# Decoder layer: low-rank attention, decayed recurrence, feed-forward with interpolated weights

A Trainium2 kernel in Tile, and a series of changes to it. Each change is traced through the code, then its result is given.

The kernel walks 2048 tokens in four groups of 512: an attention loop over `steps` (`g`, `bb`, `quad`), then a feed-forward loop over `b`. `Ordered` keeps each engine's instructions in program order, and Tile adds the waits between engines and the slot waits. Side work runs as generators: `fill` advances the head of `units` and calls `slot()` on every odd trip, and `slot()` advances every chain in `chains` by one step. Tiles share tagged slots, among them six "row" tiles in SBUF and four "mm" and four "big" banks in PSUM. The feed-forward weights are cubic interpolations, so `ffn_plan` replaces long runs of them by four nodes per segment, and the device combines raw rows, moments and segment sums.

## The inputs

The reference program's inputs, by name, type and shape:

~~~text
x: float32 [8, 256, 512]
ctx_2048: float32 [8, 256, 512]
L0_attn_Wq: float32 [512, 512]
L0_attn_Wk: float32 [512, 512]
L0_attn_Wv: float32 [512, 512]
L0_attn_Wo: float32 [512, 512]
L0_attn_Wdown: float32 [32, 32]
L0_attn_Wup: float32 [32, 32]
L0_xattn_decay: float32 [1, 16, 1]
L0_ffn_gate_cp: float32 [8134]
L0_ffn_up_cp: float32 [8134]
L0_ffn_down_cp: float32 [8134]
~~~

## The kernel

This version passes the check below.

~~~python
from contextlib import ExitStack
import numpy as np
import concourse.bass as bass
import concourse.tile as tile
from concourse import mybir
from concourse.masks import make_identity
from concourse._compat import with_exitstack
F32 = mybir.dt.float32
U32 = mybir.dt.uint32
AF = mybir.ActivationFunctionType
ALU = mybir.AluOpType
AX = mybir.AxisListType
PSUM = bass.MemoryType.PSUM
P = 128
B, T, D = 8, 256, 512
NH, DH = 16, 32
NT = B * T
DC = D // P
INTER = 2048
NCTRL = INTER * D * 10 // 1289
EPS = 1e-5
GT = 512
NG = NT // GT
TC = GT // P
ND = 4
NTILE = INTER // P
NSUM = 8
NSEG = 4
ROT = 244
WIN = 11
STEP, SPAN = 8, 129
RAW = 4 * WIN
K2 = 64
CH = 64
BASE = (
    (0, 0, 0, 0),
    (1, 1, 2, 1),
    (3, 3, 4, 4),
    (5, 5, 6, 6),
    (7, 7, 8, 8),
    (9, 9, 10, 9),
    (12, 11, 12, 11),
    (13, 13, 13, 13),
)
ALONE = (1070, 1135, 1477, 2003, 2025, 2047)
F32_MAX = float(np.finfo(np.float32).max)
def ffn_plan():
    n = INTER * D
    t = np.linspace(0.0, NCTRL - 1.0, n, dtype=np.float64)
    step = (NCTRL - 1.0) / (n - 1.0)
    period = (n - 1.0) / (NCTRL - 1.0)
    piece = np.clip(np.floor(t).astype(np.int64), 0, NCTRL - 2)
    first = (-(float(INTER) * np.arange(D))) % period
    first[first == 0] = period
    order = np.roll(np.argsort(first, kind="stable"), -ROT)
    outs, bounds = [], []
    exact = np.full(INTER, -1)
    for d in range(ND):
        rows = order[d * P : (d + 1) * P]
        lead = first[rows[0]]
        at = first[rows] + np.where(first[rows] < lead - 1e-9, period, 0.0)
        wins = []
        for j in range(-1, 18):
            b = np.clip(np.ceil(at + period * j - 1e-9).astype(int), 0, INTER)
            if b.max() > 0 and b.min() < INTER:
                wins.append((b.min(), b.max()))
                exact[b.min() : b.max()] = d
        outs.append(rows)
        bounds.append(wins)
    copies, perm = [], []
    for d in range(ND):
        todo = sorted(int(h) for h in outs[d])
        runs = []
        for r in range(26):
            m = [h for h in todo if h % 26 == r]
            while m:
                c = 1
                while c < len(m) and m[c] == m[0] + 26 * c:
                    c += 1
                runs.append((m[0], c))
                m = m[c:]
        runs.sort(key=lambda x: (x[1], x[0] // 26, x[0]))
        while runs:
            h0, c = runs.pop(0)
            best = []
            for nxt in [x for x in runs if x[1] == c]:
                dr, chain = nxt[0] - h0, [nxt]
                while (h0 + dr * (len(chain) + 1), c) in runs:
                    chain.append((h0 + dr * (len(chain) + 1), c))
                if len(chain) > len(best):
                    best = chain
            for x in best:
                runs.remove(x)
            dr = best[0][0] - h0 if best else 0
            copies.append((len(perm), h0, len(best) + 1, dr, c))
            for a in range(len(best) + 1):
                perm += [h0 + dr * a + 26 * m for m in range(c)]
        outs[d] = np.array(perm[d * P :])
    kg = piece.reshape(INTER, D)
    knots = [np.flatnonzero(np.diff(kg[i])) + 1 for i in range(INTER)]
    lows = [min(max(STEP * t - 1, 0), SPAN - WIN) for t in range(NTILE)]
    lows = [[a + SPAN * s for s in range(4)] for a in lows]
    may = [[t for t in range(NTILE) if all(any(a <= b <= a + WIN for a in lows[t]) for b in k)] for k in knots]
    segs = []
    for wins in bounds:
        edges = [0] + [x for w in wins for x in w] + [INTER]
        segs.append([(edges[2 * s], edges[2 * s + 1]) for s in range(len(wins) + 1)])
    seg_of = [
        np.array([next(s for s, (a, b) in enumerate(segs[d] + [(0, INTER)]) if a <= i < b) for i in range(INTER)])
        for d in range(ND)
    ]
    def covers(u, d):
        return range(BASE[u][d], BASE[u][d] + NSEG - (u == 0))
    def sums_for(i, d):
        if i in ALONE:
            return [0]
        return [u for u in range(NSUM) if all(e == d or seg_of[e][i] in covers(u, e) for e in range(ND))]
    room = P // ND // NSUM
    held = {(t, d, u): [] for t in range(NTILE) for d in range(ND) for u in range(NSUM)}
    choices = [
        [(t, d, u) for t in may[i] for d in ((exact[i],) if exact[i] >= 0 else range(ND)) for u in sums_for(i, d)]
        for i in range(INTER)
    ]
    def place(i, seen):
        for k in choices[i]:
            if k in seen:
                continue
            seen.add(k)
            if len(held[k]) < room:
                held[k].append(i)
                return True
            for other in list(held[k]):
                if any(k2 not in seen for k2 in choices[other]):
                    held[k].remove(other)
                    if place(other, seen):
                        held[k].append(i)
                        return True
                    held[k].append(other)
        return False
    for i in sorted(range(INTER), key=lambda i: len(choices[i])):
        assert place(i, set())
    def nodes(a, b):
        x = np.arange(a, b, dtype=np.float64)
        if b - a <= 4:
            at = np.concatenate([x, np.full(4 - len(x), float(a))])
            return at, np.eye(max(len(x), 1), 4)[: len(x)]
        at = (a + b - 1) / 2.0 - (b - 1 - a) / 2.0 * np.cos(np.pi * (np.arange(4) + 0.5) / 4)
        f = np.ones((len(x), 4))
        for k in range(4):
            for m in range(4):
                if m != k:
                    f[:, k] *= (x - at[m]) / (at[k] - at[m])
        return at, f
    def taps(sample, k):
        f = sample * step - k
        b = np.stack(
            [
                -0.5 * f + f**2 - 0.5 * f**3,
                1.0 - 2.5 * f**2 + 1.5 * f**3,
                0.5 * f + 2.0 * f**2 - 1.5 * f**3,
                -0.5 * f**2 + 0.5 * f**3,
            ]
        )
        return b, np.stack([np.clip(k + a, 0, NCTRL - 1) for a in (-1, 0, 1, 2)])
    parts = [
        np.array([sorted(held[t, d, u])[m] for d in range(ND) for m in range(room) for u in range(NSUM)])
        for t in range(NTILE)
    ]
    up_b = np.zeros((4, P, INTER // 2))
    up_i = np.zeros((4, P, INTER // 2), np.int64)
    mom = np.zeros((P, DC, 2, 64))
    for t in range(NTILE):
        places = [(np.arange(WIN)[:, None] + np.array(lows[t], dtype=np.float64)).reshape(-1)]
        inside = []
        edges = [0] + [x for a in lows[t] for x in (a, min(a + WIN, D))] + [D]
        for s in range(5):
            a, b = edges[2 * s], edges[2 * s + 1]
            inside.append(min(a, D - 1))
            at = np.full(4, float(inside[-1]))
            if b > a:
                at, f = nodes(a, b)
                for c in (s - 1, s):
                    lo, hi = max(a, c * P), min(b, (c + 1) * P)
                    if 0 <= c < DC and lo < hi:
                        mom[lo - c * P : hi - c * P, c, s - c, t :: NTILE] = f[lo - a : hi - a]
                assert a >= (s - 1) * P and b <= (s + 1) * P
            places.append(at)
        places = np.concatenate(places)
        rows = parts[t][None, :]
        within = np.concatenate([np.minimum(places[:RAW], D - 1).astype(int), np.repeat(inside, 4)])[:, None]
        b, i = taps(rows * D + places[:, None], piece[rows * D + within])
        b = b * (places < D)[None, :, None]
        at = slice(t % 2 * K2, (t % 2 + 1) * K2), slice(t // 2 * P, (t // 2 + 1) * P)
        up_b[:, at[0], at[1]], up_i[:, at[0], at[1]] = b, i
    fact = [[nodes(a, b) if b > a else (np.full(4, float(min(a, INTER - 1))), None) for a, b in s] for s in segs]
    dn_b = np.zeros((4, P, (NTILE + ND) * P))
    dn_i = np.zeros((4, P, (NTILE + ND) * P), np.int64)
    sums = np.zeros((P, NTILE, K2))
    alone = {}
    for t in range(NTILE):
        rows = parts[t]
        for d in range(ND):
            q = slice(d * 32, (d + 1) * 32)
            sample = outs[d][None, :] * INTER + rows[q, None]
            dn_b[:, q, t * P : (t + 1) * P], dn_i[:, q, t * P : (t + 1) * P] = taps(sample, piece[sample])
        for p, i in enumerate(rows):
            u = p % NSUM
            r = t % NSUM + NSUM * (p // NSUM)
            for d in range(ND):
                if d == p // 32:
                    continue
                s = seg_of[d][i]
                if i in ALONE:
                    free = [s for s in range(NSEG) if s not in covers(0, d) or segs[d][s][0] == segs[d][s][1]]
                    taken = alone.setdefault(d, [])
                    taken.append(i)
                    x = free[(len(taken) - 1) // 4] * 4 + (len(taken) - 1) % 4
                    sums[r, t // NSUM * NSUM + u, x * ND + d] = 1.0
                else:
                    x = (s - BASE[u][d]) * 4 + np.arange(4)
                    sums[r, t // NSUM * NSUM + u, x * ND + d] = fact[d][s][1][i - segs[d][s][0]]
    for u in range(NSUM):
        for d in range(ND):
            col = slice((NTILE + d) * P, (NTILE + d + 1) * P)
            for s in range(NSEG):
                a, b = segs[d][BASE[u][d] + s]
                at, inner = fact[d][BASE[u][d] + s][0], np.full(4, min(a, INTER - 1))
                if u == 0 and (s not in covers(0, d) or a == b):
                    at, inner = np.zeros(4), np.zeros(4, np.int64)
                    for k in range(min(4, len(alone[d]))):
                        at[k] = inner[k] = alone[d].pop(0)
                r = ((u % 2 * 16 + s * 4 + np.arange(4)) * 4 + u // 2)[:, None]
                c = np.arange(col.start, col.stop)[None, :]
                inner = piece[outs[d][None, :] * INTER + inner[:, None]]
                dn_b[:, r, c], dn_i[:, r, c] = taps(outs[d][None, :] * INTER + at[:, None], inner)
    assert not any(alone.values())
    return lows, mom, up_b, up_i, dn_b, dn_i, sums, copies, perm
def chunked(*parts):
    return np.ascontiguousarray(np.stack([a.reshape(4, P, -1, CH).transpose(2, 1, 0, 3) for a in parts], 2))
def blocks(a):
    o = np.zeros((P, P), np.float32)
    for j in range(0, P, DH):
        o[j : j + DH, j : j + DH] = a
    return o
class Ordered:
    class Engine:
        def __init__(self, tc, engine):
            self.tc, self.engine = tc, engine
        def __getattr__(self, name):
            f = getattr(self.engine, name)
            return lambda *a, **k: self.tc.keep_in_program_order(f(*a, **k))
    def __init__(self, tc):
        for name in ("tensor", "vector", "scalar", "gpsimd", "sync"):
            setattr(self, name, self.Engine(tc, getattr(tc.nc, name)))
@with_exitstack
def decoder_kernel(ctx: ExitStack, tc: tile.TileContext, x, xT, ctxT, wq, wkT, wvT, woT, wdownT, wup, decay, up_taps, down_taps, mom_f, sum_f, out, plan):
    nc = tc.nc
    scale = 1.0 / float(np.sqrt(DH))
    lows, copies = plan
    const = ctx.enter_context(tc.tile_pool(name="const", bufs=1, side="left"))
    small = ctx.enter_context(tc.tile_pool(name="small", bufs=4, side="left"))
    rows = ctx.enter_context(tc.tile_pool(name="rows", bufs=6, side="left"))
    ps_big = ctx.enter_context(tc.tile_pool(name="ps_big", bufs=4, space=PSUM))
    ps_mm = ctx.enter_context(tc.tile_pool(name="ps_mm", bufs=4, space=PSUM))
    ident = const.tile([P, P], F32, name="ident")
    make_identity(nc, ident)
    neghalf = const.tile([P, 4], F32, name="neghalf")
    nc.gpsimd.memset(neghalf, -0.5)
    x2 = const.tile([P, NT // P, D], F32, name="x2")
    wg = const.tile([P, INTER // 2], F32, name="wg")
    wu = const.tile([P, INTER // 2], F32, name="wu")
    wd = const.tile([P, (NTILE + ND) * P], F32, name="wd")
    done = ExitStack()
    last = done.enter_context(tc.tile_pool(name="last", bufs=1, side="right"))
    mid = ExitStack()
    att = mid.enter_context(tc.tile_pool(name="att", bufs=1, side="right"))
    first = ExitStack()
    early = first.enter_context(tc.tile_pool(name="early", bufs=1, side="right"))
    nc = Ordered(tc)
    units, chains = [], []
    def slot():
        for c in list(chains):
            if next(c, c) is c:
                chains.remove(c)
    def fill(n):
        for i in range(n):
            if units:
                next(units[0][1])
                units[0][2] -= 1
                if not units[0][2]:
                    units.pop(0)
            if i % 2:
                slot()
                some_taps()
    def norm_plain(h, s, o, other=None):
        nm = small.tile([P, 1], F32, tag="nm", name="nm")
        nc.vector.tensor_scalar(nm, s, -1.0 / D, None, ALU.mult)
        yield
        ss = small.tile([P, 1], F32, tag="ss", name="ss")
        nc.scalar.activation(o if other is None else other, h, AF.Square, bias=nm, accum_out=ss)
        yield
        va = small.tile([P, 1], F32, tag="va", name="va")
        nc.gpsimd.tensor_scalar(va, ss, 1.0 / D, EPS, ALU.mult, ALU.add)
        rs = small.tile([P, 1], F32, tag="rs", name="rs")
        nc.gpsimd.tensor_tensor(rs, va, neghalf[:, 0:1], ALU.pow)
        yield
        nc.vector.tensor_scalar(o, h, nm, rs, ALU.add, ALU.mult)
    def norm_wide(h, s, o):
        nm = small.tile([P, 1], F32, tag="nm", name="nm")
        nc.vector.tensor_scalar(nm, s, -1.0 / D, None, ALU.mult)
        mx = small.tile([P, 1], F32, tag="mx", name="mx")
        nc.vector.tensor_reduce(mx, h, AX.X, ALU.max, apply_absolute_value=True)
        yield
        nc.vector.tensor_scalar(mx, mx, 1.0, None, ALU.max)
        c = small.tile([P, 1], F32, tag="c", name="c")
        nc.vector.reciprocal(c, mx)
        nmc = small.tile([P, 1], F32, tag="nmc", name="nmc")
        nc.vector.tensor_tensor(nmc, nm, c, ALU.mult)
        ce = small.tile([P, 1], F32, tag="ce", name="ce")
        nc.vector.tensor_scalar(ce, c, c, EPS, ALU.mult, ALU.mult)
        t = small.tile([P, 1], F32, tag="t", name="t")
        nc.vector.tensor_scalar(t, mx, 2.0**-70, None, ALU.mult)
        yield
        ss = small.tile([P, 1], F32, tag="ss", name="ss")
        nc.scalar.activation(o, h, AF.Square, bias=nmc, scale=c, accum_out=ss)
        yield
        va = small.tile([P, 1], F32, tag="va", name="va")
        nc.vector.tensor_scalar(va, ss, 1.0 / D, ce, ALU.mult, ALU.add)
        rs = small.tile([P, 1], F32, tag="rs", name="rs")
        nc.gpsimd.tensor_tensor(rs, va, neghalf[:, 0:1], ALU.pow)
        tt = small.tile([P, 1], F32, tag="tt", name="tt")
        nc.vector.tensor_scalar(tt, t, t, ss, ALU.mult, ALU.mult)
        ok = small.tile([P, 1], F32, tag="ok", name="ok")
        nc.vector.tensor_scalar(ok, tt, F32_MAX * 2.0**-140, c, ALU.is_le, ALU.mult)
        yield
        rc = small.tile([P, 1], F32, tag="rc", name="rc")
        nc.vector.tensor_tensor(rc, rs, ok, ALU.mult)
        nc.vector.tensor_scalar(o, h, nm, rc, ALU.add, ALU.mult)
    folded, qkvs, rs, sums, xs, yTs = {}, {}, {}, {}, {}, {}
    def taps():
        todo = [(up_taps, s, (wg, wu)) for s in range(INTER // 2 // CH)]
        todo += [(down_taps, s, (wd,)) for s in range(wd.shape[1] // CH)]
        loaded = []
        for at in range(len(todo) + 1):
            if at < len(todo):
                src, s, ws = todo[at]
                c = att.tile([P, 3, 4, CH], F32, tag="taps", name="taps", bufs=2)
                nc.sync.dma_start(out=c[:, : len(ws) + 1], in_=src[s])
                loaded.append(c)
            if at:
                _, s, ws = todo[at - 1]
                c = loaded.pop(0)
                for j, w in enumerate(ws):
                    c4 = c[:, j + 1]
                    nc.gpsimd.tensor_tensor(c4, c4, c[:, 0], ALU.mult)
                    nc.gpsimd.tensor_tensor(c4[:, 0:2, :], c4[:, 0:2, :], c4[:, 2:4, :], ALU.add)
                    nc.gpsimd.tensor_tensor(w[:, s * CH : (s + 1) * CH], c4[:, 0, :], c4[:, 1, :], ALU.add)
            yield
    def some_taps():
        made[0] += 0.62
        while made[0] >= 1:
            made[0] -= 1
            next(weights, None)
    weights, made = taps(), [0]
    def group_tiles(g):
        pool, tag = (att, "odd") if g % 2 else (early, "even")
        return [pool.tile([P, DC, GT], F32, tag=f"{n}_{tag}", name=f"{n}_g") for n in "qkv"]
    def load_x(g):
        xT_g = early.tile([P, DC, GT], F32, tag="xT", name="xT_g")
        nc.sync.dma_start(out=xT_g, in_=xT[:, g * GT : (g + 1) * GT].rearrange("(c p) t -> p c t", p=P))
        return xT_g
    def evict_qkv(g, name, m, ps):
        o = qkvs[g]["qkv".index(name)][:, m, :]
        if name == "q":
            nc.scalar.mul(o, ps, scale)
        elif name == "k":
            nc.vector.tensor_copy(o, ps)
        else:
            nc.scalar.copy(o, ps)
    def project(g, name, m, xT_g):
        ps = ps_mm.tile([P, GT], F32, tag="mm", name=f"ps_{name}")
        for c in range(DC):
            if name == "v":
                lhsT, rhs = xT_g[:, c, m * P : (m + 1) * P], folded[name][:, c, :]
            else:
                lhsT, rhs = folded[name][:, c, m * P : (m + 1) * P], xT_g[:, c, :]
            nc.tensor.matmul(ps, lhsT=lhsT, rhs=rhs, start=(c == 0), stop=(c == DC - 1))
            if c < DC - 1:
                yield
        evict_qkv(g, name, m, ps)
        yield
    def projections(g, xT_g):
        qkvs[g] = group_tiles(g)
        return [[name, project(g, name, m, xT_g), DC] for name in "qkv" for m in range(DC)]
    def recur(n):
        r = last.tile([P, DC, T], F32, tag="r", name="r", bufs=2)
        nc.sync.dma_start(out=r, in_=ctxT[:, n * T : (n + 1) * T].rearrange("(c p) t -> p c t", p=P))
        rs[n] = r
        yield
        yield
        nc.gpsimd.tensor_tensor(r, r, r, ALU.mult)
        yield
        yield
        for ch in range(DC):
            nc.vector.tensor_tensor_scan(
                r[:, ch, :], dec[:, ch : ch + 1].to_broadcast([P, T]), r[:, ch, :], 0.0, ALU.mult, ALU.add
            )
            yield
    def scores(s):
        g, bb, quad = steps[s]
        qT, kT, _ = qkvs[g]
        t0 = bb * T
        sc = [ps_big.tile([P, 2, T], F32, tag="big", name="sc") for _ in range(4)]
        for qc in range(2):
            for j in range(4):
                at = slice(j * DH, (j + 1) * DH)
                nc.tensor.matmul(
                    sc[j][:, qc, :],
                    lhsT=qT[at, quad, t0 + qc * P : t0 + (qc + 1) * P],
                    rhs=kT[at, quad, t0 : t0 + T],
                    start=True,
                    stop=True,
                )
        return sc
    def exponentials(s, j, sc):
        g, bb, quad = steps[s]
        n = g * 2 + bb
        if n not in sums:
            sums[n] = small.tile([P, 2, NH], F32, tag="sums", name="sums")
        h = quad * 4 + j
        nmax = small.tile([P, 2], F32, tag="nmax", name="nmax")
        nc.vector.tensor_reduce(nmax, sc, AX.X, ALU.max, negate=True)
        e = att.tile([P, 2, T], F32, tag="e", name="e", bufs=6)
        for qc in range(2):
            nc.scalar.activation(
                e[:, qc, :], sc[:, qc, :], AF.Exp, bias=nmax[:, qc : qc + 1], accum_out=sums[n][:, qc, h : h + 1]
            )
        return e
    def transposed(e):
        tr = ps_mm.tile([P, 2, T], F32, tag="mm", name="tr_e")
        for kc in range(2):
            for qc in range(2):
                nc.tensor.transpose(tr[:, kc, qc * P : (qc + 1) * P], e[:, qc, kc * P : (kc + 1) * P], ident)
        return tr
    def evicted(tr, copy):
        eT = att.tile([P, 2, T], F32, tag="eT", name="eT", bufs=4)
        copy(eT, tr)
        return eT
    def weighted(s, eTs, av):
        g, bb, quad = steps[s]
        v_g = qkvs[g][2]
        for kc in range(2):
            for j in range(4):
                h = quad * 4 + j
                nc.tensor.matmul(
                    av[j * DH : (j + 1) * DH, quad % 2, :],
                    lhsT=v_g[:, bb * 2 + kc, h * DH : (h + 1) * DH],
                    rhs=eTs[j][:, kc, :],
                    start=(kc == 0),
                    stop=(kc == 1),
                )
    def load_rows(n):
        xs[n] = []
        for qc in range(2):
            x_t = rows.tile([P, D], F32, tag="row", name="x_t")
            r0 = (n * 2 + qc) * P
            nc.sync.dma_start(out=x_t, in_=x[r0 : r0 + P, :])
            xs[n].append(x_t)
    def output(n, qc):
        ps = ps_mm.tile([P, D], F32, tag="mm", name="ps_o")
        for c in range(DC):
            nc.tensor.matmul(
                ps,
                lhsT=yTs[n][c // 2][:, c % 2, qc * P : (qc + 1) * P],
                rhs=w_o[:, c, :],
                start=(c == 0),
                stop=(c == DC - 1),
            )
            if c < DC - 1:
                yield
        h1 = rows.tile([P, D], F32, tag="row", name="h1")
        s1 = small.tile([P, 1], F32, tag="s1", name="s1")
        nc.vector.scalar_tensor_tensor(h1, ps, 1.0, xs[n][qc], ALU.mult, ALU.add, accum_out=s1)
        chains.append(norms(n, qc, h1, s1))
        yield
    def norms(n, qc, h1, s1):
        x1 = rows.tile([P, D], F32, tag="row", name="x1")
        yield from norm_plain(h1, s1, x1)
        tr = ps_mm.tile([P, D], F32, tag="mm", name="tr_r")
        for c in range(DC):
            nc.tensor.transpose(tr[:, c * P : (c + 1) * P], rs[n][:, c, qc * P : (qc + 1) * P], ident)
        yield
        h2 = rows.tile([P, D], F32, tag="row", name="h2")
        s2 = small.tile([P, 1], F32, tag="s2", name="s2")
        nc.vector.scalar_tensor_tensor(h2, tr, 1.0, x1, ALU.add, ALU.mult, accum_out=s2)
        yield from norm_wide(h2, s2, x2[:, n * 2 + qc, :])
    bd_down = early.tile([P, P], F32, name="bd_down")
    bd_up = early.tile([P, P], F32, name="bd_up")
    dec = const.tile([P, DC], F32, name="dec")
    bd_qk = early.tile([P, P], F32, name="bd_qk")
    bd_vo = early.tile([P, P], F32, name="bd_vo")
    w_q = early.tile([P, DC, D], F32, name="w_q")
    w_k = early.tile([P, DC, D], F32, name="w_k")
    w_v = early.tile([P, DC, D], F32, name="w_v")
    w_o = last.tile([P, DC, D], F32, name="w_o")
    folded.update(q=w_q, k=w_k, v=w_v)
    xT_g = early.tile([P, DC, GT], F32, tag="xT", name="xT_g")
    for c in range(DC):
        nc.sync.dma_start(out=w_k[:, c, :], in_=wkT[c * P : (c + 1) * P, :])
        nc.scalar.dma_start(out=xT_g[:, c, :], in_=xT[c * P : (c + 1) * P, 0:GT])
    nc.scalar.dma_start(out=bd_down, in_=wdownT)
    nc.scalar.dma_start(out=bd_up, in_=wup)
    nc.scalar.dma_start(out=dec, in_=decay)
    raw_q = att.tile([P, DC, D], F32, tag="q_odd", name="raw_q")
    nc.sync.dma_start(out=raw_q, in_=wq.rearrange("(c p) i -> p c i", p=P))
    nc.sync.dma_start(out=w_v, in_=wvT.rearrange("(c p) i -> p c i", p=P))
    raw_o = att.tile([P, DC, D], F32, tag="k_odd", name="raw_o")
    nc.sync.dma_start(out=raw_o, in_=woT.rearrange("(c p) i -> p c i", p=P))
    idle = rows.tile([P, D], F32, tag="row", name="idle")
    nc.vector.memset(idle, 1.0)
    ps = ps_mm.tile([P, D], F32, tag="mm", name="ps_idle")
    for n in (D, D, D // 2):
        nc.tensor.matmul(ps[:, :n], lhsT=idle[:, :P], rhs=idle[:, :n], start=True, stop=True)
    NQ = NH // 4
    steps = [(g, bb, quad) for g in range(NG) for bb in range(GT // T) for quad in range(NQ)]
    qkvs[0] = group_tiles(0)
    ks = [ps_big.tile([P, GT], F32, tag="big", name="ps_k0") for _ in range(DC)]
    for c in range(DC):
        for m in range(DC):
            nc.tensor.matmul(
                ks[m], lhsT=w_k[:, c, m * P : (m + 1) * P], rhs=xT_g[:, c, :], start=(c == 0), stop=(c == DC - 1)
            )
    ps = ps_mm.tile([P, 2, P], F32, tag="mm", name="ps_bd")
    nc.tensor.matmul(ps[:, 0, :], lhsT=bd_down, rhs=bd_down, start=True, stop=True)
    nc.tensor.matmul(ps[:, 1, :], lhsT=bd_up, rhs=bd_down, start=True, stop=True)
    nc.vector.tensor_copy(bd_qk, ps[:, 0, :])
    nc.scalar.copy(bd_vo, ps[:, 1, :])
    for m in range(DC):
        evict_qkv(0, "k", m, ks[m])
    for m in range(DC):
        ps = ps_mm.tile([P, D], F32, tag="mm", name="ps_wq")
        for o in range(DC):
            nc.tensor.matmul(
                ps[:, o * P : (o + 1) * P], lhsT=raw_q[:, o, m * P : (m + 1) * P], rhs=bd_qk, start=True, stop=True
            )
        (nc.vector.tensor_copy if m % 2 else nc.scalar.copy)(w_q[:, m, :], ps)
    for name in "qv":
        for m in range(DC):
            for _ in project(0, name, m, xT_g):
                pass
    xT_g = load_x(1)
    chains.append(recur(0))
    sc = scores(0)
    es = [exponentials(0, j, sc[j]) for j in range(4)]
    for m in range(DC):
        ps = ps_mm.tile([P, D], F32, tag="mm", name="ps_wo")
        nc.tensor.matmul(ps, lhsT=bd_vo, rhs=raw_o[:, m, :], start=True, stop=True)
        (nc.vector.tensor_copy if m % 2 else nc.scalar.copy)(w_o[:, m, :], ps)
    slot()
    ffn = {}
    def open_inputs():
        pool = ctx.enter_context(tc.tile_pool(name="inputs", bufs=1, side="left"))
        ffn["pool"] = pool
        ffn["mom"] = mid.enter_context(tc.tile_pool(name="mom", bufs=1, side="right"))
        ffn["dram"] = ctx.enter_context(tc.tile_pool(name="dram", bufs=2, space=bass.MemoryType.DRAM))
        ffn["mf"] = pool.tile([P, DC, 2, K2], F32, name="mf")
        nc.sync.dma_start(out=ffn["mf"], in_=mom_f)
    xgs, reads = {}, []
    def windows(xd, xt, xg):
        past = SPAN * ND - D
        nc.sync.dma_start(out=xd[4 * (SPAN - past) + 3 :: 4, :], in_=xt[:past, 0, :])
        for h, odd, n, j0 in ((0, 0, NTILE // 2 - 1, 1), (1, NTILE - 1, NTILE // 2 - 1, 0)):
            for t, m, j in ((odd, 1, odd // 2), (2 * j0 + h, n, j0)):
                step = 4 * (lows[t + 2][0] - lows[t][0]) if m > 1 else 0
                from_ = bass.AP(xd.tensor, xd.offset + 4 * lows[t][0] * GT, [[GT, RAW], [step * GT, m], [1, GT]])
                nc.sync.dma_start(out=xg[h * K2 : h * K2 + RAW, j : j + m, :], in_=from_)
    def moments(md, xg):
        for h in range(2):
            to = h * K2 + RAW
            from_ = bass.AP(md.tensor, md.offset + h * GT, [[NTILE * GT, 20], [2 * GT, NTILE // 2], [1, GT]])
            nc.sync.dma_start(out=xg[to : to + 20], in_=from_)
    def inputs(b):
        pool, mf = ffn["pool"], ffn["mf"]
        xt = pool.tile([P, DC, GT], F32, tag="x2T", name="x2T")
        xd = ffn["dram"].tile([4 * SPAN, GT], F32, tag="xd", name="xd")
        md = ffn["dram"].tile([1, 20 * NTILE, GT], F32, tag="md", name="md")
        xg = pool.tile([P, NTILE // 2, GT], F32, tag="xg", name="xg", bufs=2)
        xgs[b] = xg
        for c in range(DC):
            tr = ps_mm.tile([P, GT], F32, tag="mm", name="tr_x2")
            for t in range(TC):
                nc.tensor.transpose(tr[:, t * P : (t + 1) * P], x2[:, b * TC + t, c * P : (c + 1) * P], ident)
            (nc.vector.tensor_copy if c % 2 else nc.scalar.copy)(xt[:, c, :], tr)
            nc.gpsimd.dma_start(out=xd[c : 4 * (P - 1 - c) + c + 1 : 4, :], in_=xt[c:, c, :])
            if c:
                row = 4 * (SPAN - c) + c - 1
                nc.sync.dma_start(out=xd[row : row + 4 * c - 3 : 4, :], in_=xt[:c, c, :])
            yield
        if b > 1:
            reads.append(lambda: windows(xd, xt, xg))
        else:
            windows(xd, xt, xg)
        mo = ffn["mom"].tile([P, ND, GT], F32, tag="fin", name="mom")
        ps = {}
        for c in range(DC):
            for s in (c, c + 1):
                if s // 2 not in ps:
                    ps[s // 2] = ps_mm.tile([P, GT], F32, tag="mm", name="ps_mom")
                at = slice(s % 2 * K2, (s % 2 + 1) * K2)
                nc.tensor.matmul(
                    ps[s // 2][at, :],
                    lhsT=mf[:, c, s - c, :],
                    rhs=xt[:, c, :],
                    start=(s == c + 1 or c == 0),
                    stop=(s == c or c == DC - 1),
                )
            if c == 1:
                nc.vector.tensor_copy(mo[:, 0, :], ps[0])
            if c == DC - 1:
                nc.vector.tensor_copy(mo[:, 1, :], ps[1])
                nc.scalar.copy(mo[:K2, 2, :], ps[2][:K2, :])
                nc.gpsimd.dma_start(out=md[:, : 2 * P].rearrange("h (c p) t -> (h p) c t", p=P), in_=mo[:, :2, :])
                nc.gpsimd.dma_start(out=md[0, 2 * P :], in_=mo[:K2, 2, :])
                if b > 1:
                    reads.append(lambda: moments(md, xg))
                else:
                    moments(md, xg)
            yield
    pending = None
    for s, (g, bb, quad) in enumerate(steps):
        n = g * 2 + bb
        if quad == 0 and bb == 0:
            if g + 1 < NG:
                units += projections(g + 1, xT_g)
            else:
                first.close()
                open_inputs()
                units += [["i", inputs(0), 2 * DC], ["i", inputs(1), 2 * DC]]
        if quad == 0 and n:
            load_rows(n - 1)
            o = [["o", output(n - 1, qc), DC] for qc in range(2)]
            if bb and g + 1 < NG:
                units[1:1] = o[:1]
                units.append(o[1])
            else:
                units[1:1] = o
            chains.append(recur(n))
        more = s + 1 < len(steps)
        if more and steps[s + 1][0] != g:
            while any(u[0] != "o" for u in units):
                fill(4)
            if g + 2 < NG:
                xT_g = load_x(g + 2)
        if more:
            sc = scores(s + 1)
        after = []
        def ahead(j):
            if more:
                after.append(exponentials(s + 1, j, sc[j]))
        if quad % 2:
            rec = small.tile([P, 2, 8], F32, tag="rec", name="rec")
            nc.vector.reciprocal(rec, sums[n][:, :, quad // 2 * 8 : quad // 2 * 8 + 8])
            wide = att.tile([P, 2, 8, DH], F32, tag="wide", name="wide")
            nc.vector.tensor_copy(wide, rec.unsqueeze(3).to_broadcast([P, 2, 8, DH]))
        tr0 = transposed(es[0])
        ahead(0)
        eTs = [evicted(tr0, nc.vector.tensor_copy)]
        tr1 = transposed(es[1])
        tr2 = transposed(es[2])
        if pending is not None:
            y, av = pending
            nc.vector.tensor_tensor(y, av, y, ALU.mult)
            pending = None
        eTs.append(evicted(tr1, nc.scalar.copy))
        ahead(1)
        eTs.append(evicted(tr2, nc.vector.tensor_copy))
        fill(2)
        tr3 = transposed(es[3])
        ahead(2)
        eTs.append(evicted(tr3, nc.scalar.copy))
        ahead(3)
        fill(6 if g + 1 < NG else 2)
        if quad % 2:
            tr = ps_mm.tile([P, 2, T], F32, tag="mm", name="tr_rec")
            for q in range(2):
                for qc in range(2):
                    nc.tensor.transpose(
                        tr[:, q, qc * P : (qc + 1) * P],
                        wide[:, qc, q * 4 : q * 4 + 4, :].rearrange("p h r -> p (h r)"),
                        ident,
                    )
            y = last.tile([P, 2, T], F32, tag="yT", name="yT", bufs=4)
            nc.scalar.copy(y, tr)
            yTs.setdefault(n, []).append(y)
        else:
            av = ps_mm.tile([P, 2, T], F32, tag="mm", name="av")
        weighted(s, eTs, av)
        if quad % 2:
            pending = y, av
        es = after
    y, av = pending
    nc.vector.tensor_tensor(y, av, y, ALU.mult)
    nc.scalar.activation(neghalf[:, 3:4], neghalf[:, 2:3], AF.Silu)
    for _ in weights:
        pass
    mid.close()
    load_rows(NG * 2 - 1)
    units += [["o", output(NG * 2 - 1, qc), DC] for qc in range(2)]
    work = ctx.enter_context(tc.tile_pool(name="work", bufs=2, side="left"))
    sf = work.tile([P, NTILE, K2], F32, name="sf", bufs=1)
    nc.sync.dma_start(out=sf, in_=sum_f)
    made[0] = -1e9
    inters, ys, sorted_, xps, nats = {}, {}, {}, {}, {}
    def gate_up(b, j):
        pgs, pus = [], []
        for w, pool, tag, to in ((wg, ps_mm, "mm", pgs), (wu, ps_big, "big", pus)):
            for h in range(2):
                at = slice(h * K2, (h + 1) * K2)
                ps = pool.tile([P, GT], F32, tag=tag, name="pg" if w is wg else "pu")
                nc.tensor.matmul(ps, lhsT=w[at, j * P : (j + 1) * P], rhs=xgs[b][at, j, :], start=True, stop=True)
                to.append(ps)
        for h in range(2):
            sg = work.tile([P, GT], F32, tag="sg", name="sg")
            nc.scalar.activation(sg, pgs[h], AF.Silu)
            inter = work.tile([P, GT], F32, tag="inter", name="inter", bufs=NTILE)
            nc.vector.tensor_tensor(inter, pus[h], sg, ALU.mult)
            inters[b, 2 * j + h] = inter
    def gather(b, t):
        g, r = t // NSUM, t % NSUM
        if not r:
            nats[b, g] = work.tile([P, NSUM, GT], F32, tag=f"nat{g}", name="nat", bufs=1)
        nc.sync.dma_start(out=nats[b, g][r::NSUM], in_=inters[b, t])
    def exact(b, t):
        if t == 0:
            ys[b] = [ps_big.tile([P, GT], F32, tag="big", name=f"y{d}") for d in range(ND)]
        for d in range(ND):
            q = slice(d * 32, (d + 1) * 32)
            nc.tensor.matmul(
                ys[b][d], lhsT=wd[q, t * P : (t + 1) * P], rhs=inters[b, t][q, :], start=(t == 0), stop=False
            )
    def into_sums(b, v):
        if v == 0:
            sorted_[b] = late.tile([P, ND, GT], F32, tag="fin", name="fin")
        acc = ps_mm.tile([P, GT], F32, tag="mm", name="ps_s")
        for g in range(NTILE // NSUM):
            for a in range(2):
                u = 2 * v + a
                nc.tensor.matmul(
                    acc[a * K2 : (a + 1) * K2, :],
                    lhsT=sf[:, g * NSUM + u, :],
                    rhs=nats[b, g][:, u, :],
                    start=(g == 0),
                    stop=(g == NTILE // NSUM - 1),
                )
        o = work.tile([P, GT], F32, tag="inter", name="sum", bufs=NTILE)
        (nc.vector.tensor_copy if v % 2 else nc.scalar.copy)(o, acc)
        nc.gpsimd.dma_start(out=sorted_[b][v::ND], in_=o)
    def finish(b):
        y = late.tile([P, ND, GT], F32, tag="ys", name="ys")
        for d in range(ND):
            nc.tensor.matmul(
                ys[b][d],
                lhsT=wd[:, (NTILE + d) * P : (NTILE + d + 1) * P],
                rhs=sorted_[b][:, d, :],
                start=False,
                stop=True,
            )
            (nc.vector.tensor_copy if d % 2 else nc.scalar.copy)(y[:, d, :], ys[b][d])
        ys[b] = y
    def outcome(b, t):
        tr = ps_mm.tile([P, D], F32, tag="mm", name="tr_y")
        for d in range(ND):
            nc.tensor.transpose(tr[:, d * P : (d + 1) * P], ys[b][:, d, t * P : (t + 1) * P], ident)
        yield
        h3 = rows.tile([P, D], F32, tag="row", name="h3")
        s3 = small.tile([P, 1], F32, tag="s3", name="s3")
        nc.vector.scalar_tensor_tensor(h3, tr, 1.0, xps[b][:, t, :], ALU.mult, ALU.add, accum_out=s3)
        yield from norm_plain(h3, s3, h3, tr)
        r0 = (b * TC + t) * P
        nc.sync.dma_start(out=out[r0 : r0 + P, :], in_=h3)
    def residual(b):
        xp = late.tile([P, TC, D], F32, tag="x2p", name="x2p")
        xps[b] = xp
        i = 0
        for at, h0, n, dr, m in copies:
            for a in range(n):
                nc.gpsimd.tensor_copy(
                    xp[:, :, at + a * m : at + (a + 1) * m],
                    x2[:, b * TC : (b + 1) * TC, h0 + dr * a : h0 + dr * a + 26 * (m - 1) + 1 : 26],
                )
                i += 1
                if i % 6 == 0:
                    yield
    def settle():
        while chains:
            slot()
    for b in range(NG):
        if 0 < b < NG - 1:
            units.append(["i", inputs(b + 1), 2 * DC])
            fill(DC)
        for j in range(NTILE // 2):
            gate_up(b, j)
            gather(b, 2 * j)
            gather(b, 2 * j + 1)
            if b:
                slot()
            if b and j == 2:
                fill(DC)
        if b == 0:
            fill(2 * DC)
        while reads:
            reads.pop(0)()
        for t in range(NTILE):
            exact(b, t)
            if b and t == 0:
                chains += [outcome(b - 1, c) for c in range(TC)]
            slot()
            if b == 0 and t < 5:
                slot()
            if b == 0 and t == 4:
                settle()
                done.close()
                late = ffn["mom"] = ctx.enter_context(tc.tile_pool(name="late", bufs=1, side="right"))
            if t == 7:
                settle()
                chains.append(residual(b))
                for v in range(NSUM // 2):
                    into_sums(b, v)
        assert not units
        finish(b)
    chains += [outcome(NG - 1, t) for t in range(TC)]
    settle()
    mid.close()
def kernel(
    x,
    ctx_2048,
    L0_attn_Wq,
    L0_attn_Wk,
    L0_attn_Wv,
    L0_attn_Wo,
    L0_attn_Wdown,
    L0_attn_Wup,
    L0_xattn_decay,
    L0_ffn_gate_cp,
    L0_ffn_up_cp,
    L0_ffn_down_cp,
):
    import concourse.bacc as bacc
    from concourse.bass_utils import run_bass_kernel_spmd
    x = np.asarray(x).reshape(NT, D)
    lows, mom, up_b, up_i, dn_b, dn_i, sums, copies, perm = ffn_plan()
    pad = np.zeros((4, P, -dn_b.shape[2] % CH))
    dn_b, dn_i = np.concatenate([dn_b, pad], 2), np.concatenate([dn_i, pad.astype(np.int64)], 2)
    ins = {
        "x": x,
        "xT": x.T,
        "ctxT": np.asarray(ctx_2048).reshape(NT, D).T,
        "wq": L0_attn_Wq,
        "wkT": np.asarray(L0_attn_Wk).T,
        "wvT": np.asarray(L0_attn_Wv).T,
        "woT": np.asarray(L0_attn_Wo).T,
        "wdownT": blocks(np.asarray(L0_attn_Wdown).T),
        "wup": blocks(L0_attn_Wup),
        "decay": np.repeat(np.asarray(L0_xattn_decay).reshape(NH), DH).reshape(DC, P).T,
        "up_taps": chunked(up_b.astype(np.float32), np.asarray(L0_ffn_gate_cp)[up_i], np.asarray(L0_ffn_up_cp)[up_i]),
        "down_taps": chunked(dn_b.astype(np.float32), np.asarray(L0_ffn_down_cp)[dn_i]),
        "mom_f": mom.astype(np.float32),
        "sum_f": sums.astype(np.float32),
    }
    nc = bacc.Bacc("TRN2", target_bir_lowering=False, num_devices=1)
    arrays, args = {}, []
    for name, a in ins.items():
        a = np.ascontiguousarray(a)
        arrays[f"in_{name}"] = a
        args.append(nc.dram_tensor(f"in_{name}", a.shape, mybir.dt.from_np(a.dtype), kind="ExternalInput").ap())
    args.append(nc.dram_tensor("out_0", (NT, D), F32, kind="ExternalOutput").ap())
    with tile.TileContext(nc) as tc:
        decoder_kernel(tc, *args, (lows, copies))
    r = run_bass_kernel_spmd(nc, [arrays], core_ids=[0])
    return r.results[0]["out_0"][:, np.argsort(perm)].reshape(B, T, D)
~~~

## The check

Each version is built for the chip and then run in the instruction-level simulator with its race detector on. The run must end, and the outputs must be finite and agree with the reference within bounds. A version can fail by a data race (a PSUM bank conflict among them), a semaphore race, a deadlock, NaN or inf, wrong values, a read of memory that it has not written, or a refusal by the build. The simulator fills memory that was never written with NaN and refuses most reads of bytes that still belong to an earlier tile. Tile gives a tile its slot at its first write; tiles of one tag take their slots in the order in which the code first writes them, while other ready work may be reordered; a deadlock over slots is found when the kernel is built.

## Change 1, to the kernel above

~~~diff
--- before.py
+++ after.py
@@ -292,12 +292,12 @@
             if i % 2:
                 slot()
                 some_taps()
-    def norm_plain(h, s, o, other=None):
+    def norm_plain(h, s, o):
         nm = small.tile([P, 1], F32, tag="nm", name="nm")
         nc.vector.tensor_scalar(nm, s, -1.0 / D, None, ALU.mult)
         yield
         ss = small.tile([P, 1], F32, tag="ss", name="ss")
-        nc.scalar.activation(o if other is None else other, h, AF.Square, bias=nm, accum_out=ss)
+        nc.scalar.activation(o, h, AF.Square, bias=nm, accum_out=ss)
         yield
         va = small.tile([P, 1], F32, tag="va", name="va")
         nc.gpsimd.tensor_scalar(va, ss, 1.0 / D, EPS, ALU.mult, ALU.add)
@@ -639,11 +639,19 @@
         if quad == 0 and n:
             load_rows(n - 1)
             o = [["o", output(n - 1, qc), DC] for qc in range(2)]
-            if bb and g + 1 < NG:
+            if bb and g + 2 == NG:
+                units += o
+            elif bb and g + 1 < NG:
                 units[1:1] = o[:1]
                 units.append(o[1])
+            elif g + 1 < NG:
+                units[1:1] = o
             else:
-                units[1:1] = o
+                at = sum(u[0] == "o" for u in units)
+                units[at:at] = o
+            if bb or g + 1 < NG:
+                chains.append(recur(n))
+        if quad == 2 and g + 1 == NG and not bb:
             chains.append(recur(n))
         more = s + 1 < len(steps)
         if more and steps[s + 1][0] != g:
@@ -679,7 +687,7 @@
         ahead(2)
         eTs.append(evicted(tr3, nc.scalar.copy))
         ahead(3)
-        fill(6 if g + 1 < NG else 2)
+        fill((6, 6, 5, 3)[g])
         if quad % 2:
             tr = ps_mm.tile([P, 2, T], F32, tag="mm", name="tr_rec")
             for q in range(2):
@@ -754,7 +762,7 @@
                 )
         o = work.tile([P, GT], F32, tag="inter", name="sum", bufs=NTILE)
         (nc.vector.tensor_copy if v % 2 else nc.scalar.copy)(o, acc)
-        nc.gpsimd.dma_start(out=sorted_[b][v::ND], in_=o)
+        nc.sync.dma_start(out=sorted_[b][v::ND], in_=o)
     def finish(b):
         y = late.tile([P, ND, GT], F32, tag="ys", name="ys")
         for d in range(ND):
@@ -775,9 +783,10 @@
         h3 = rows.tile([P, D], F32, tag="row", name="h3")
         s3 = small.tile([P, 1], F32, tag="s3", name="s3")
         nc.vector.scalar_tensor_tensor(h3, tr, 1.0, xps[b][:, t, :], ALU.mult, ALU.add, accum_out=s3)
-        yield from norm_plain(h3, s3, h3, tr)
+        o = rows.tile([P, D], F32, tag="row", name="o")
+        yield from norm_plain(h3, s3, o)
         r0 = (b * TC + t) * P
-        nc.sync.dma_start(out=out[r0 : r0 + P, :], in_=h3)
+        nc.sync.dma_start(out=out[r0 : r0 + P, :], in_=o)
     def residual(b):
         xp = late.tile([P, TC, D], F32, tag="x2p", name="x2p")
         xps[b] = xp
@@ -797,23 +806,21 @@
     for b in range(NG):
         if 0 < b < NG - 1:
             units.append(["i", inputs(b + 1), 2 * DC])
-            fill(DC)
         for j in range(NTILE // 2):
             gate_up(b, j)
             gather(b, 2 * j)
             gather(b, 2 * j + 1)
             if b:
                 slot()
-            if b and j == 2:
-                fill(DC)
+                fill(1)
         if b == 0:
             fill(2 * DC)
         while reads:
             reads.pop(0)()
         for t in range(NTILE):
             exact(b, t)
-            if b and t == 0:
-                chains += [outcome(b - 1, c) for c in range(TC)]
+            if b and t < TC:
+                chains.append(outcome(b - 1, t))
             slot()
             if b == 0 and t < 5:
                 slot()
@@ -828,7 +835,9 @@
                     into_sums(b, v)
         assert not units
         finish(b)
-    chains += [outcome(NG - 1, t) for t in range(TC)]
+    for t in range(TC):
+        chains.append(outcome(NG - 1, t))
+        slot()
     settle()
     mid.close()
 def kernel(
~~~

The change reorders the attention loop's `output`, `recur` and `inputs` work, gives `outcome` a second row tile `o`, spreads `inputs` and `outcome` calls, and moves the `sorted_` DMAs to `nc.sync`. Two things are to be checked: whether every `h1` of `output` finds a free "row" slot without waiting on later vector work, and whether `recur(6)` issues all its scans before `norms` transposes `rs[6]`.

`output` writes `h1` in its fourth unit, and `norms` last reads it in its fourth step. Step (2, 1, 3) finishes both `output(4, qc)`, leaving `norms(4, 0)` two steps in: `h1` and `x1` of (4, 0) and `h1` of (4, 1) are held. `load_rows(5)` adds two `x_t`.

In (3, 0, 0), `h1` of (5, 0) frees one `x_t`, `norms(4, 0)` frees its `h1`, and `norms(4, 1)` writes `x1`: five held. In (3, 0, 1), `fill(2)` writes `h2` of (4, 0), freeing its `x1`, then `x1` of (5, 0): six. `fill(3)` then issues `h1` of (5, 1), a seventh. The remaining `x_t` is read by that very instruction; the other five are freed by vector instructions of later `slot()` calls, behind it in program order.

`recur(6)`, appended at (3, 0, 2), takes two steps per loop step, so its fourth scan is issued in (3, 1, 1), and `norms(6, 0)` transposes in (3, 1, 2). That place holds; the vector queue is stuck earlier.

Verdict: it deadlocks.

Result: the version deadlocked.

~~~text
DeadlockException: Deadlock detected!
Tile h1_3315 (needed by I-3317, InstTensorScalarPtr from kernel.py::251) is waiting for a slot of tag 'row' of pool 'rows' (bufs=6); all of that tag's slots are held by h1_3104, h1_3210, h2_3284, x1_3188, x1_3221, x_t_3135.
Tile tr_rec_3359 (needed by I-3360, InstMatmult from kernel.py::251) is waiting for a slot of tag 'mm' of pool 'ps_mm' (bufs=4); all of that tag's slots are held by av_3226, ps_o_3224, tr_r_3339, tr_x2_3351.
If the tiles on a line above must be live at the same time, raise bufs= for their tag or give some of them another tag.
  line 886, in kernel: with tile.TileContext(nc) as tc:
~~~

## Change 2, to the kernel above

~~~diff
--- before.py
+++ after.py
@@ -821,14 +821,18 @@
                 settle()
                 done.close()
                 late = ffn["mom"] = ctx.enter_context(tc.tile_pool(name="late", bufs=1, side="right"))
-            if t == 7:
+            if t in (2, 3, 4, 5):
+                fill(1)
+            if t == 9:
                 settle()
                 chains.append(residual(b))
                 for v in range(NSUM // 2):
                     into_sums(b, v)
         assert not units
         finish(b)
-    chains += [outcome(NG - 1, t) for t in range(TC)]
+    for t in range(TC):
+        chains.append(outcome(NG - 1, t))
+        slot()
     settle()
     mid.close()
 def kernel(
~~~

The change moves the settling of `chains`, `residual(b)` and `into_sums` from `t == 7` to `t == 9`, adds `fill(1)` calls, and starts the last four `outcome` chains one slot apart. Two things are to be checked: whether all copies of `residual(NG - 1)` into `xps` are issued before the first `outcome` reads it, and whether each `tr_y` and `h3` gets a slot that earlier-issued work releases.

`residual` yields after every six copies, one copy per run of columns 26 apart. `first` advances 14.855 per column modulo 128.93, so 26 columns move it by -0.55. Each of the 26 classes spans at most 10.6, with starts over 4.7 apart, so each of the four group cuts splits at most three: at most 38 copies, seven steps. Slots at `t` 10 to 15 give six. The seventh falls in the slot where `outcome(3, 0)` only transposes; `xps` is read one slot later.

The `fill(1)` calls make one trip with `i = 0`, so they call no `slot()`, and all units are already used. The final chains need four `tr_y` for four "mm" slots, freed by the copies of `acc` issued at `t == 9`. They need four `h3` of six "row" slots; the older `h3` tiles had their stores issued by that `settle()`. For earlier groups the four chains start at `t == 0` and end at `t == 4`. `Square` writes `tr`, so `h3` stays intact. Every wait points to earlier-issued work.

Verdict: it passes the check.

Result: the version passed the check.

## Change 3, on top of change 2

~~~diff
--- before.py
+++ after.py
@@ -292,12 +292,12 @@
             if i % 2:
                 slot()
                 some_taps()
-    def norm_plain(h, s, o, other=None):
+    def norm_plain(h, s, o):
         nm = small.tile([P, 1], F32, tag="nm", name="nm")
         nc.vector.tensor_scalar(nm, s, -1.0 / D, None, ALU.mult)
         yield
         ss = small.tile([P, 1], F32, tag="ss", name="ss")
-        nc.scalar.activation(o if other is None else other, h, AF.Square, bias=nm, accum_out=ss)
+        nc.scalar.activation(o, h, AF.Square, bias=nm, accum_out=ss)
         yield
         va = small.tile([P, 1], F32, tag="va", name="va")
         nc.gpsimd.tensor_scalar(va, ss, 1.0 / D, EPS, ALU.mult, ALU.add)
@@ -596,10 +596,13 @@
                 row = 4 * (SPAN - c) + c - 1
                 nc.sync.dma_start(out=xd[row : row + 4 * c - 3 : 4, :], in_=xt[:c, c, :])
             yield
-        if b > 1:
-            reads.append(lambda: windows(xd, xt, xg))
-        else:
-            windows(xd, xt, xg)
+        past = SPAN * ND - D
+        nc.sync.dma_start(out=xd[4 * (SPAN - past) + 3 :: 4, :], in_=xt[:past, 0, :])
+        for h, odd, n, j0 in ((0, 0, NTILE // 2 - 1, 1), (1, NTILE - 1, NTILE // 2 - 1, 0)):
+            for t, m, j in ((odd, 1, odd // 2), (2 * j0 + h, n, j0)):
+                step = 4 * (lows[t + 2][0] - lows[t][0]) if m > 1 else 0
+                from_ = bass.AP(xd.tensor, xd.offset + 4 * lows[t][0] * GT, [[GT, RAW], [step * GT, m], [1, GT]])
+                nc.sync.dma_start(out=xg[h * K2 : h * K2 + RAW, j : j + m, :], in_=from_)
         mo = ffn["mom"].tile([P, ND, GT], F32, tag="fin", name="mom")
         ps = {}
         for c in range(DC):
@@ -621,10 +624,10 @@
                 nc.scalar.copy(mo[:K2, 2, :], ps[2][:K2, :])
                 nc.gpsimd.dma_start(out=md[:, : 2 * P].rearrange("h (c p) t -> (h p) c t", p=P), in_=mo[:, :2, :])
                 nc.gpsimd.dma_start(out=md[0, 2 * P :], in_=mo[:K2, 2, :])
-                if b > 1:
-                    reads.append(lambda: moments(md, xg))
-                else:
-                    moments(md, xg)
+                for h in range(2):
+                    to = h * K2 + RAW
+                    from_ = bass.AP(md.tensor, md.offset + h * GT, [[NTILE * GT, 20], [2 * GT, NTILE // 2], [1, GT]])
+                    nc.sync.dma_start(out=xg[to : to + 20], in_=from_)
             yield
     pending = None
     for s, (g, bb, quad) in enumerate(steps):
@@ -754,7 +757,7 @@
                 )
         o = work.tile([P, GT], F32, tag="inter", name="sum", bufs=NTILE)
         (nc.vector.tensor_copy if v % 2 else nc.scalar.copy)(o, acc)
-        nc.gpsimd.dma_start(out=sorted_[b][v::ND], in_=o)
+        nc.sync.dma_start(out=sorted_[b][v::ND], in_=o)
     def finish(b):
         y = late.tile([P, ND, GT], F32, tag="ys", name="ys")
         for d in range(ND):
@@ -775,9 +778,10 @@
         h3 = rows.tile([P, D], F32, tag="row", name="h3")
         s3 = small.tile([P, 1], F32, tag="s3", name="s3")
         nc.vector.scalar_tensor_tensor(h3, tr, 1.0, xps[b][:, t, :], ALU.mult, ALU.add, accum_out=s3)
-        yield from norm_plain(h3, s3, h3, tr)
+        o = rows.tile([P, D], F32, tag="row", name="o")
+        yield from norm_plain(h3, s3, o)
         r0 = (b * TC + t) * P
-        nc.sync.dma_start(out=out[r0 : r0 + P, :], in_=h3)
+        nc.sync.dma_start(out=out[r0 : r0 + P, :], in_=o)
     def residual(b):
         xp = late.tile([P, TC, D], F32, tag="x2p", name="x2p")
         xps[b] = xp
@@ -795,25 +799,21 @@
         while chains:
             slot()
     for b in range(NG):
-        if 0 < b < NG - 1:
-            units.append(["i", inputs(b + 1), 2 * DC])
-            fill(DC)
         for j in range(NTILE // 2):
             gate_up(b, j)
             gather(b, 2 * j)
             gather(b, 2 * j + 1)
             if b:
                 slot()
-            if b and j == 2:
-                fill(DC)
         if b == 0:
             fill(2 * DC)
-        while reads:
-            reads.pop(0)()
+        if 0 < b < NG - 1:
+            units.append(["i", inputs(b + 1), 2 * DC])
+        fill(4)
         for t in range(NTILE):
             exact(b, t)
-            if b and t == 0:
-                chains += [outcome(b - 1, c) for c in range(TC)]
+            if b and t in (5, 6, 7, 8):
+                chains.append(outcome(b - 1, t - 5))
             slot()
             if b == 0 and t < 5:
                 slot()
~~~

The change moves `inputs(b + 1)` after the `gate_up` loop with its `xg` reads inline, starts `outcome` chains at `t` 5 to 8 with a second row tile `o`, and moves the `sorted_` DMAs to `nc.sync`. Two things are to be checked: whether the staggered `h3` and `o` tiles fit the six "row" slots, and whether all eight `inputs` units run before `sorted_[b]` takes the "fin" slot.

`outcome` writes `h3` in its second step, `o` in its third (`Square`), and reads `h3` last in its fifth. Chains start at `t` 5, 6, 7, 8. Through `t == 8` five tiles are written: three `h3`, two `o`. At `t == 9` chain 0 goes first and its vector `tensor_scalar` frees the first `h3`; then the third `o` and fourth `h3` bring the count to six. The fourth `o` is written in the next slot, behind chain 1's fifth step, which frees another `h3`. The final four chains, one slot apart, follow the same count.

For `b` 1 and 2, `fill(4)` runs units one to four, and `fill(1)` at `t` 2 to 5 the rest. `mo` is first written by unit six at `t == 3`, and its DMAs into `md` are issued at `t == 5`. `sorted_[b]` takes "fin" at `t == 9`. `xg` of `b + 1` reuses the slot of `b - 1`, whose `gate_up` reads were issued an iteration earlier, so the inline reads wait on nothing later.

Verdict: it passes the check.

Result: the version passed the check.

## Change 4, to the kernel above

~~~diff
--- before.py
+++ after.py
@@ -710,7 +710,7 @@
     sf = work.tile([P, NTILE, K2], F32, name="sf", bufs=1)
     nc.sync.dma_start(out=sf, in_=sum_f)
     made[0] = -1e9
-    inters, ys, sorted_, xps, nats = {}, {}, {}, {}, {}
+    inters, ys, sorted_, xps, nats, late_chains = {}, {}, {}, {}, {}, []
     def gate_up(b, j):
         pgs, pus = [], []
         for w, pool, tag, to in ((wg, ps_mm, "mm", pgs), (wu, ps_big, "big", pus)):
@@ -732,12 +732,18 @@
         nc.sync.dma_start(out=nats[b, g][r::NSUM], in_=inters[b, t])
     def exact(b, t):
         if t == 0:
-            ys[b] = [ps_big.tile([P, GT], F32, tag="big", name=f"y{d}") for d in range(ND)]
-        for d in range(ND):
-            q = slice(d * 32, (d + 1) * 32)
-            nc.tensor.matmul(
-                ys[b][d], lhsT=wd[q, t * P : (t + 1) * P], rhs=inters[b, t][q, :], start=(t == 0), stop=False
-            )
+            ys[b] = [ps_big.tile([P, D], F32, tag="big", name=f"y{c}") for c in range(TC)]
+        for i in range(TC):
+            for d in range(ND):
+                c = (i + d) % TC
+                q = slice(d * 32, (d + 1) * 32)
+                nc.tensor.matmul(
+                    ys[b][c][:, d * P : (d + 1) * P],
+                    lhsT=inters[b, t][q, c * P : (c + 1) * P],
+                    rhs=wd[q, t * P : (t + 1) * P],
+                    start=(t == 0 and i == 0),
+                    stop=False,
+                )
     def into_sums(b, v):
         if v == 0:
             sorted_[b] = late.tile([P, ND, GT], F32, tag="fin", name="fin")
@@ -756,26 +762,25 @@
         (nc.vector.tensor_copy if v % 2 else nc.scalar.copy)(o, acc)
         nc.gpsimd.dma_start(out=sorted_[b][v::ND], in_=o)
     def finish(b):
-        y = late.tile([P, ND, GT], F32, tag="ys", name="ys")
-        for d in range(ND):
-            nc.tensor.matmul(
-                ys[b][d],
-                lhsT=wd[:, (NTILE + d) * P : (NTILE + d + 1) * P],
-                rhs=sorted_[b][:, d, :],
-                start=False,
-                stop=True,
-            )
-            (nc.vector.tensor_copy if d % 2 else nc.scalar.copy)(y[:, d, :], ys[b][d])
-        ys[b] = y
+        for c in range(TC):
+            for d in range(ND):
+                nc.tensor.matmul(
+                    ys[b][c][:, d * P : (d + 1) * P],
+                    lhsT=sorted_[b][:, d, c * P : (c + 1) * P],
+                    rhs=wd[:, (NTILE + d) * P : (NTILE + d + 1) * P],
+                    start=False,
+                    stop=(d == ND - 1),
+                )
+            chain = outcome(b, c)
+            next(chain)
+            late_chains.append(chain)
     def outcome(b, t):
-        tr = ps_mm.tile([P, D], F32, tag="mm", name="tr_y")
-        for d in range(ND):
-            nc.tensor.transpose(tr[:, d * P : (d + 1) * P], ys[b][:, d, t * P : (t + 1) * P], ident)
-        yield
         h3 = rows.tile([P, D], F32, tag="row", name="h3")
         s3 = small.tile([P, 1], F32, tag="s3", name="s3")
-        nc.vector.scalar_tensor_tensor(h3, tr, 1.0, xps[b][:, t, :], ALU.mult, ALU.add, accum_out=s3)
-        yield from norm_plain(h3, s3, h3, tr)
+        nc.vector.scalar_tensor_tensor(h3, ys[b][t], 1.0, xps[b][:, t, :], ALU.mult, ALU.add, accum_out=s3)
+        yield
+        o = work.tile([P, D], F32, tag="o", name="o", bufs=2)
+        yield from norm_plain(h3, s3, h3, o)
         r0 = (b * TC + t) * P
         nc.sync.dma_start(out=out[r0 : r0 + P, :], in_=h3)
     def residual(b):
@@ -812,8 +817,9 @@
             reads.pop(0)()
         for t in range(NTILE):
             exact(b, t)
-            if b and t == 0:
-                chains += [outcome(b - 1, c) for c in range(TC)]
+            if t == 0:
+                chains += late_chains
+                late_chains.clear()
             slot()
             if b == 0 and t < 5:
                 slot()
@@ -828,7 +834,7 @@
                     into_sums(b, v)
         assert not units
         finish(b)
-    chains += [outcome(NG - 1, t) for t in range(TC)]
+    chains += late_chains
     settle()
     mid.close()
 def kernel(
~~~

The change accumulates the down projection with tokens on partitions, so `outcome` reads `ys[b][c]` from PSUM without transposes, its first step running inside `finish`. Two things are to be checked: whether each `ys[b][c]` bank gets its single `start=True` matmul before any other write of that accumulation, and whether `residual(b)` has issued all its copies into `xps[b]` before `finish(b)` reads it.

`start=(t == 0 and i == 0)` is true for four matmuls, and with `i == 0`, `c = (i + d) % TC` equals `d`. Each bank therefore gets one starting matmul, the first write of its accumulation, and the other column blocks find clear bits. `residual(b)` is appended at `t == 7`; eight slots at `t` 8 to 15 allow 48 copies. Its runs come from 26 residue classes with at most three split at each of four cuts, so at most 38, all issued before `finish(b)`. Both places hold.

The operands start at partition `d * 32`, so `d` is the row tile. In `exact(0, 0)`, `i = 0, d = 1` writes `y1` columns 128 to 255 from row tile 32. Three matmuls later `i = 1, d = 0` writes `y1` columns 0 to 127 from row tile 0. Both cover all 128 partitions. Only tensor program order lies between them.

The Trainium skill, "PSUM — Partial Sum Buffer", says different row tiles of one tiling mode writing one bank and quadrant collide, with an error from 4 fp32 columns up; "TensorE: Matmul & The Clock Gate" shows row tiles overlapping. These two 128-column writes race.

Verdict: it fails with a data race.

Result: the version failed with a data race.

~~~text
PsumBankConflict: PSUM bank conflict (core 0): PE WRITE(y1_4284) and the earlier PE WRITE(y1_4284) both use PSUM bank 3, partitions 0-31, and nothing orders them: the earlier instruction is PE instruction #1507 and engine PE is only synchronized with PE instructions through #1489. PSUM collision: two Tensor Engine matmuls from different row tiles (stationary operands at SBUF partitions 32 and 0, tiling mode 32x128) write the same PSUM bank quadrant (partitions 0-127 and 0-127) without ordering. The PE array runs different row tiles of one tiling mode concurrently; on trn2 this is NRT error 1004 (PSUM_COLLISION) at 4 or more fp32 columns per matmul and silently wrong sums at 1-2 columns. Order the two with a semaphore wait, or put them on different banks. (neuron-cc's scheduler fences such pairs, in a pass concourse does not run; Tile serializes the accesses to each PSUM bank.)
[cut]
~~~

## Change 5, to the kernel above

~~~diff
--- before.py
+++ after.py
@@ -621,10 +621,10 @@
                 nc.scalar.copy(mo[:K2, 2, :], ps[2][:K2, :])
                 nc.gpsimd.dma_start(out=md[:, : 2 * P].rearrange("h (c p) t -> (h p) c t", p=P), in_=mo[:, :2, :])
                 nc.gpsimd.dma_start(out=md[0, 2 * P :], in_=mo[:K2, 2, :])
-                if b > 1:
-                    reads.append(lambda: moments(md, xg))
-                else:
-                    moments(md, xg)
+                for h in range(2):
+                    to = h * K2 + RAW
+                    from_ = bass.AP(md.tensor, md.offset + h * GT, [[NTILE * GT, 20], [2 * GT, NTILE // 2], [1, GT]])
+                    nc.sync.dma_start(out=xg[to : to + 20], in_=from_)
             yield
     pending = None
     for s, (g, bb, quad) in enumerate(steps):
~~~

The change issues the reads of `md` into `xg` directly inside `inputs` for every `b`, while the `windows` reads stay deferred through `reads` for `b > 1`. Two things are to be checked: whether the `xg` slot that the `md` reads now write first has no `gate_up` reads outstanding, and whether those reads on `nc.sync` wait only on work issued ahead of them.

`xg` has `bufs=2`, so `xg` of group 2 reuses the slot of group 0, and group 3 that of group 1. The `md` reads are issued by the eighth unit of `inputs(b + 1)`, in the `fill(DC)` at `j == 2` of iteration `b`. All `gate_up(b - 1, j)` matmuls were issued an iteration earlier, and `gate_up(b, j)` reads the other slot. The reads fill partitions 44 to 63 and 108 to 127; the deferred `windows` writes 0 to 43 and 64 to 107. `reads` is emptied before `exact(b, 0)`, so both parts are issued before `gate_up(b + 1, 0)`.

On `nc.sync` the `md` reads stand behind the gathers of `j` 0 to 2 and wait for the two `gpsimd` stores into `md`. Those wait for the copies into `mo`, and these for the `ps_mom` matmuls; all precede them in the code. The "fin" slot of `mo` was last read by the matmuls of `finish(b - 1)`. Later gathers queue behind the reads, but nothing the reads need depends on them, so no circle forms.

Verdict: it passes the check.

Result: the version passed the check.

## Change 6, on top of change 3

~~~diff
--- before.py
+++ after.py
@@ -770,6 +770,32 @@
             )
             (nc.vector.tensor_copy if d % 2 else nc.scalar.copy)(y[:, d, :], ys[b][d])
         ys[b] = y
+    def last_finish(b):
+        y = late.tile([P, ND, GT], F32, tag="ys", name="ys")
+        acc, ys[b] = ys[b], y
+        chain = [outcome(b, t) for t in range(TC)]
+        def close(d, h):
+            at = slice(h * T, (h + 1) * T)
+            nc.tensor.matmul(
+                acc[d][:, at],
+                lhsT=wd[:, (NTILE + d) * P : (NTILE + d + 1) * P],
+                rhs=sorted_[b][:, d, at],
+                start=False,
+                stop=True,
+            )
+            (nc.vector.tensor_copy if d % 2 else nc.scalar.copy)(y[:, d, at], acc[d][:, at])
+        def on(*ts):
+            for t in ts:
+                next(chain[t], None)
+        for d in range(ND):
+            close(d, 0)
+        close(0, 1)
+        close(1, 1)
+        on(0)
+        close(2, 1)
+        on(0, 1, 0)
+        close(3, 1)
+        on(2, 3, 0, 1, 1, 2, 1, 2, 3, 2, 3, 3, 0, 1, 2, 3)
     def outcome(b, t):
         tr = ps_mm.tile([P, D], F32, tag="mm", name="tr_y")
         for d in range(ND):
@@ -829,11 +855,11 @@
                 for v in range(NSUM // 2):
                     into_sums(b, v)
         assert not units
-        finish(b)
-    for t in range(TC):
-        chains.append(outcome(NG - 1, t))
-        slot()
-    settle()
+        if b == NG - 1:
+            settle()
+            last_finish(b)
+        else:
+            finish(b)
     mid.close()
 def kernel(
     x,
~~~

The change replaces the last `finish` and its `outcome` chains with `last_finish`, which closes the accumulators in token halves and steps the four chains in a hand-written order. Two things are to be checked: whether each `h3` and `o` finds one of the six "row" slots released by work issued before it, and whether each `tr_y` transpose reads only parts of `y` that `close` has already written.

An `outcome` chain writes `h3` in its second step, `o` in its third, and frees `h3` only through the `tensor_scalar` of its fifth; `o` is stored after that. `on(0)` and `on(0, 1, 0)` take chain 0 through three steps, holding its `h3` and `o`, and chain 1 through one. In the last `on`, the entries before the ninth give chain 1 its `h3` and `o` and chain 2 its `h3` and `o`. All six "row" slots are held.

The ninth entry, `3`, is chain 3's second step: a vector `scalar_tensor_tensor` writing a seventh tile. The first fifth step is the thirteenth entry, `0`, whose vector `tensor_scalar` would free a slot. `Ordered` places it behind the blocked instruction, so the write waits for a release that waits for the write.

`outcome` 0 and 1 transpose tokens 0 to 255, which `close(d, 0)` wrote for all four `d`; 2 and 3 start after `close(3, 1)`. That place holds, yet the chains cannot proceed past chain 3's `h3`.

Verdict: it deadlocks.

Result: the version deadlocked.

~~~text
DeadlockException: Deadlock detected!
Tile h3_5828 (needed by I-5830, InstTensorScalarPtr from kernel.py::251) is waiting for a slot of tag 'row' of pool 'rows' (bufs=6); all of that tag's slots are held by h3_5779, h3_5808, h3_5816, o_5782, o_5811, o_5819.
If the tiles on a line above must be live at the same time, raise bufs= for their tag or give some of them another tag.
  line 907, in kernel: with tile.TileContext(nc) as tc:
~~~
